# A change to a kernel

A Trainium2 kernel in raw Bass. Each change is traced through the code before it is run; then its result is given, and at the end why.

## The inputs

The reference program's inputs, by name, type and shape:

~~~text
x: float32 [100000, 64]
src: int32 [50000]
dst: int32 [50000]
edge_attr_64: float32 [50000, 64]
L0_gnn_eps: float32 [1]
L1_gnn_W1: float32 [3, 64, 128]
L1_gnn_b1: float32 [3, 128]
L1_gnn_gamma: float32 [3, 128]
L1_gnn_beta: float32 [3, 128]
L1_gnn_W2: float32 [3, 128, 64]
L1_gnn_b2: float32 [3, 64]
L1_gnn_eps: float32 [3]
L2_gnn_WQ: float32 [64, 64]
L2_gnn_bQ: float32 [64]
L2_gnn_WK: float32 [64, 64]
L2_gnn_bK: float32 [64]
L2_gnn_WE: float32 [64, 64]
L2_gnn_bE: float32 [64]
L2_gnn_WV: float32 [64, 64]
L2_gnn_bV: float32 [64]
L3_gnn_W: float32 [64, 128]
L3_gnn_gamma: float32 [64]
L3_gnn_beta: float32 [64]
L3_gnn_running_mean: float32 [64]
L3_gnn_running_var: float32 [64]
~~~

## The kernel

This version passes the check below. Parts that the changes do not touch are left out, as marked.

~~~python
import concourse.bass as bass
from concourse import mybir
from contextlib import ExitStack, contextmanager
FP32 = mybir.dt.float32
INT32 = mybir.dt.int32
BF16 = mybir.dt.bfloat16
FP16 = mybir.dt.float16
ALU = mybir.AluOpType
ACT = mybir.ActivationFunctionType
AX = mybir.AxisListType
P = 128
N_NODES, N_EDGES, D, HID, HEADS = 100000, 50000, 64, 128, 8
CH = 16
CHUNK = P * CH
STEPS = 25
# ... lines 16 to 22 left out
QT = 4
ESTEPS = -(-TILES // (2 * QT))
COLS = 400
# ... lines 26 to 30 left out
WT = 4
NODE_SPLIT = N_EDGES // 400
GROUP = 8
RING_GROUPS = 10
# ... lines 35 to 38 left out
class Stage:
# ... lines 40 to 44 left out
    def sem(self, name):
        self.sems.append(self.nc.alloc_semaphore(name=f"{self.name}_{name}"))
        return self.sems[-1]
    def pair(self, name):
        return [self.sem(f"{name}0"), self.sem(f"{name}1")]
    def sb(self, name, shape, dt=FP32):
        return self.ctx.enter_context(self.nc.sbuf_tensor(f"{self.name}_{name}", shape, dt))
    def ps(self, name, shape):
        return self.ctx.enter_context(self.nc.psum_tensor(f"{self.name}_{name}", shape, FP32))
    def block(self):
        return self.nc.Block()
# ... lines 56 to 60 left out
def wait(eng, sem, value):
    if not (isinstance(value, int) and value <= 0):
        eng.wait_ge(sem, value)
def loop(eng, steps, step, peel_last=False):
    step(0)
    with eng.Fori(1, steps - peel_last) as i:
        step(i)
    if peel_last:
        step(steps - 1)
def chunk(table, c):
    return table[bass.ds(c * CHUNK, CHUNK), :].rearrange("(p j) f -> p j f", p=P)
def flat_chunk(table, c):
    return table[bass.ds(c * CHUNK, CHUNK), :].rearrange("(p j) f -> p (j f)", p=P)
def setup(nc, st, I, C, src_rows, dst_rows):
    stage, loaded, built, turned = (st.sem(x) for x in ("stg_filled", "params_loaded", "consts_built", "turned"))
    rows_loaded, rows_stored, cols_ready = st.sem("rows_loaded"), st.sem("rows_stored"), st.sem("cols_ready")
    var_ready, std_ready, dve_done = st.sem("var_ready"), st.sem("std_ready"), st.sem("dve_done")
    NB = COLS // 4
    rows = [st.sb(f"idx_rows{k}", [NB, 4, P], INT32) for k in range(2)]
# ... lines 80 to 110 left out
    with st.block() as block:
        @block.gpsimd
        def _(pool):
# ... lines 114 to 118 left out
            nc.gpsimd.memset(C["lower"][:, :], 1.0).then_inc(stage, 1)
# ... lines 120 to 129 left out
        def _(sp):
            sp.wait_ge(stage, 9)
            for k, name in enumerate(("src", "dst")):
                whole = I[name][0:full * P].rearrange("(t e) -> t e", e=P)
                sp.dma_start(rows[k][:, 0:3, :], whole[0:3 * NB, :].rearrange("(b t) e -> t b e", b=3)).then_inc(rows_loaded, 16)
                sp.dma_start(rows[k][0:full - 3 * NB, 3, :], whole[3 * NB:full, :]).then_inc(rows_loaded, 16)
                sp.dma_start(rows[k][full - 3 * NB:full - 3 * NB + 1, 3, 0:tail], row1(I[name][full * P:N_EDGES])).then_inc(rows_loaded, 16)
            for to, of in loads:
                sp.dma_start(to, of).then_inc(loaded, 16)
            sp.wait_ge(rows_loaded, 96)
            for k, table in enumerate((src_rows, dst_rows)):
                sp.dma_start(table.rearrange("(b t) e -> t b e", b=4), rows[k][:, :, :]).then_inc(rows_stored, 16)
            sp.wait_ge(rows_stored, 32)
            sp.wait_ge(loaded, 16 * NL)
        @block.tensor
        def _(pe):
            pe.wait_ge(built, 2)
            for k in range(2):
                pe.wait_ge(cols_ready, k + 1)
                for b in range(4):
                    last = nc.tensor.transpose(cols_ps[k][:, b * NB:(b + 1) * NB], rows_f[k][:, b, :], C["iden"][0:NB, 0:NB])
                last.then_inc(turned, 1)
            pe.wait_ge(loaded, 16 * NL)
            nc.tensor.transpose(w3_ps[:, 0:D], w3[:, :], C["iden"][0:D, 0:D]).then_inc(turned, 1)
        @block.vector
        def _(dve):
            dve.wait_ge(rows_loaded, 96)
            for k in range(2):
                nc.vector.tensor_copy(rows_f[k][:, :, :], rows[k][:, :, :]).then_inc(cols_ready, 1)
            for k, name in enumerate(("src", "dst")):
                dve.wait_ge(turned, k + 1)
                nc.vector.tensor_copy(C[name + "_f"][:, :], cols_ps[k][:, 0:COLS])
                nc.vector.tensor_copy(C[name + "_i"][:, :], cols_ps[k][:, 0:COLS])
            dve.wait_ge(stage, 9)
            nc.vector.tensor_copy(C["spare"][:, :], C["spare_i"][:, :])
# ... lines 165 to 168 left out
            nc.vector.tensor_scalar(var, var, BN_EPS, None, ALU.add).then_inc(var_ready, 1)
# ... lines 170 to 174 left out
        def _(act):
            act.wait_ge(var_ready, 1)
            nc.scalar.activation(C["ec"][:, 3 * D:4 * D], C["ec"][:, 3 * D:4 * D], ACT.Sqrt).then_inc(std_ready, 1)
def plan(nc, st, I, C, dst_rows):
    loaded, loaded2, laid, tail, summed, packed = (st.sem(x) for x in ("loaded", "loaded2", "laid", "tail", "summed", "packed"))
    rel_done = st.sem("rel_done")
    NB, W = COLS // 4, WINDOWS
    rows = st.sb("rows", [NB, 4, P], INT32)
# ... lines 183 to 194 left out
    with st.block() as block:
        @block.sync
        def _(sp):
            sp.dma_start(rows[:, :, :], dst_rows.rearrange("(b t) e -> t b e", b=4)).then_inc(loaded, 16)
            sp.dma_start(a[:, :], I["dst"].rearrange("(p j) -> p j", j=COLS)).then_inc(loaded, 16)
            sp.dma_start(b[:, :], I["dst"].rearrange("(p j) -> p j", j=COLS)).then_inc(loaded, 16)
            sp.wait_ge(loaded, 48)
            n = NODE_SPLIT - 1
            sp.dma_start(b[0:n, :], I["dst"][1:1 + n * COLS].rearrange("(p j) -> p j", j=COLS)).then_inc(loaded2, 16)
            sp.dma_start(b[n:n + 1, 0:COLS - 1], I["dst"][1 + n * COLS:N_EDGES].rearrange("(p j) -> p j", p=1)).then_inc(loaded2, 16)
            sp.wait_ge(loaded2, 32)
        @block.gpsimd
        def _(pool):
            nc.gpsimd.iota(thr_i[:, :], pattern=[[WIN, W + 1]], base=0, channel_multiplier=0).then_inc(laid, 1)
            nc.gpsimd.iota(lo_i[:, :], pattern=[[GROUP, CHUNKS], [0, WPC]], base=-GROUP, channel_multiplier=0).then_inc(laid, 1)
            nc.gpsimd.iota(hi_i[:, :], pattern=[[GROUP, CHUNKS], [0, WPC]], base=2 * GROUP - WT, channel_multiplier=0).then_inc(laid, 1)
            nc.gpsimd.iota(C["place_i"][:, :], pattern=[[1, NPP], [NPP, P]], base=0, channel_multiplier=0).then_inc(laid, 1)
        @block.tensor
        def _(pe):
            pe.wait_ge(tail, 12)
            for k in range(8):
                ps = full if k < 4 else begun
                last = nc.tensor.matmul(ps[:, 0:W + 1], C["ones_sq"][0:NB, :], below[k][:, :], start=k % 4 == 0, stop=k % 4 == 3)
            last.then_inc(summed, 1)
            pe.wait_ge(packed, 1)
            nc.tensor.matmul(verdict[:, 0:4], C["ones_sq"][:, :], bad[:, :], start=True, stop=True).then_inc(summed, 1)
        @block.vector
        def _(dve):
# ... lines 223 to 230 left out
            dve.wait_ge(loaded, 48)
# ... lines 232 to 264 left out
            def window_targets(w):
                _, firsts = nc.values_load_multi_w_load_instructions(t0_i[0:1, bass.ds(w, 4)], engines=[mybir.EngineType.DVE], min_val=0, max_val=COLS - WT,
# ... lines 267 to 274 left out
            nc.vector.tensor_tensor(rel, rel, thr_i[:, 0:W].unsqueeze(2).to_broadcast([P, W, WT]), ALU.subtract).then_inc(rel_done, 1)
def window_sum(nc, st, C, base_table, h_table=None, messages=None):
# ... lines 277 to 282 left out
    admitted = st.sem("admitted")
# ... lines 284 to 296 left out
    def ring_part(i, s, part):
        tiles = bass.ds(((2 * i + s) % RING_GROUPS) * GROUP, GROUP)
# ... lines 299 to 304 left out
    with st.block() as block:
        @block.sync
        def _(sp):
            def load(i, s):
                wait(sp, t_stored[s], 16 * i)
                sp.dma_start(base[s][:, :, :], windows(base_table, 2 * i + s)).then_inc(base_loaded[s], 16)
            def step(i, last):
                for s in range(2):
                    wait(sp, t_ready[s], i + 1)
                    sp.dma_start(windows(base_table, 2 * i + s), base[s][:, :, :]).then_inc(t_stored[s], 16)
                    if not last:
                        load(i + 1, s)
            load(0, 0)
            load(0, 1)
            pairs(sp, step)
            for s in range(2):
                sp.wait_ge(t_stored[s], 16 * STEPS)
        @block.gpsimd
        def _(pool):
            def step(i, last):
                for s in range(2):
                    if messages is not None:
                        wait(pool, r_done[s], i)
                        group = messages[bass.ds((2 * i + s) * (GROUP // QT), GROUP // QT), :, :].rearrange("q p f -> p q f")
                        pool.dma_start(raw[s][:, :, :].rearrange("p (q t) f -> p q (t f)", t=QT), group).then_inc(gathered[s], 16)
                        continue
                    wait(pool, idx_ready[s], i + 1)
                    wait(pool, r_done[s], i)
                    nc.gpsimd.sem_inc(admitted, 1)
                    for k in range(GROUP):
                        pool.indirect_dma_start(out=raw[s][:, k, :], out_offset=None, in_=h_table,
                                                in_offset=bass.IndirectOffsetOnAxis(ap=gi[s][:, k:k + 1], axis=0)).then_inc(gathered[s], 16)
            pairs(pool, step)
        @block.scalar
        def _(act):
            def columns(i, s):
                wait(act, gathered[s], GATHERED * i)
                nc.scalar.copy(gi[s][:, :], C["src_i"][:, bass.ds((2 * i + s) * GROUP, GROUP)]).then_inc(idx_ready[s], 1)
            def windows_of(i, s):
                wait(act, hot_ready[1], 2 * i + s - 1)
                nc.scalar.copy(rel[s][:, :], C["rel"][:, bass.ds((2 * i + s) * WPC * WT, WPC * WT)]).then_inc(rel_ready[s], 1)
            def split(i, s):
                wait(act, gathered[s], GATHERED * (i + 1))
                wait(act, hot_used[1], 2 * i + s - 2)
                nc.scalar.copy(ring_part(i, s, 0), raw[s][:, :, :]).then_inc(hi_done[s], 1)
                wait(act, r_done[s], i + 1)
                nc.scalar.copy(ring_part(i, s, 1), rest[s][:, :, :]).then_inc(mid_done[s], 1)
            def step(i, last):
                for s in range(2):
                    if not last and messages is None:
                        columns(i + 1, s)
                    if not (last and s):
                        split(*G1(i, s))
                        windows_of(*G1(i, s))
# ... lines 359 to 365 left out
        def _(dve):
# ... lines 367 to 380 left out
            def combine(i, s):
# ... lines 382 to 384 left out
                nc.vector.tensor_tensor(total, total, agg[s][:, :, 0:D], ALU.add).then_inc(half_added[s], 1)
                wait(dve, half_added[s], i + 1)
                nc.vector.tensor_tensor(total, total, agg[s][:, :, D:2 * D], ALU.add).then_inc(t_ready[s], 1)
            def step(i, last):
                for s in range(2):
                    if not (last and s):
                        remainder(*G1(i, s))
                    one_hot(i, s, 0)
                    if not (last and s):
                        low(*G1(i, s))
                    one_hot(i, s, 1)
                    if s or not (isinstance(i, int) and i == 0):
                        combine(i - 1 + s, 1 - s)
# ... lines 398 to 400 left out
            combine(STEPS - 1, 1)
        @block.tensor
        def _(pe):
            def step(i, last):
                for s in range(2):
# ... lines 406 to 408 left out
                    for r in range(2):
                        wait(pe, hot_ready[r], 2 * i + s + 1)
                        for j in range(HW):
                            w = (2 * i + s) * WPC + r * HW + j
                            _, at = nc.values_load_multi_w_load_instructions(
                                C["ring_off"][0:1, bass.ds(w * WT, WT)], engines=[mybir.EngineType.PE], min_val=0, max_val=RT - 1,
                                skip_runtime_bounds_check_because="the plan takes them modulo the ring")
                            for k in range(NPP):
                                to = agg[s][:, (r * HW + j) * NPP + k, :]
                                for t in range(WT):
                                    ones = hot[r][:, j * WT + t, k * P:(k + 1) * P]
                                    nc.tensor.matmul(to, ones, ring_hm[:, bass.ds(at[t], 1), :], start=t == 0, stop=False)
# ... lines 421 to 464 stand in the diff
                             "std_ready", "rstd_ready", "h_ready", "base_ready", "h_stored", "base_stored"))
    kept = st.pair("kept")
    x = [st.sb(f"x{s}", [P, CH, D]) for s in range(2)]
    xc = [st.sb(f"xc{s}", [P, CH, D]) for s in range(2)]
    sq = [st.sb(f"sq{s}", [P, CH, D]) for s in range(2)]
    h = [st.sb(f"h{s}", [P, CH, D]) for s in range(2)]
# ... lines 471 to 473 left out
    wide = lambda t: t[:, :].unsqueeze(2).to_broadcast([P, CH, D])
    with st.block() as block:
        @block.sync
        def _(sp):
            def step(i):
                for s in range(2):
                    wait(sp, used[s], i)
                    if add_source:
                        wait(sp, kept[s], i)
                    c = 2 * i + s
                    if padded or not isinstance(i, int) or c < NODE_CHUNKS:
                        sp.dma_start(x[s][:, :, :], chunk(source, c)).then_inc(loaded[s], 16)
                    elif c == NODE_CHUNKS:
                        rows = source[c * CHUNK:N_NODES, :].rearrange("(p j) f -> p j f", j=CH)
                        sp.dma_start(x[s][0:NODE_PARTS, :, :], rows).then_inc(loaded[s], 16)
                    else:
                        sp.dma_start(x[s][:, :, :], chunk(source, s)).then_inc(loaded[s], 16)
            loop(sp, STEPS, step, peel_last=True)
        @block.vector
        def _(dve):
            def step(i):
                for s in range(2):
                    wait(dve, loaded[s], 16 * i + 16)
                    wait(dve, h_ready[s], i)
                    nc.vector.tensor_reduce(s1[s][:, :], x[s][:, :, :], AX.X, ALU.add).then_inc(summed[s], 1)
                    wait(dve, summed[s], i + 1)
                    nc.vector.tensor_scalar(mean[s][:, :], s1[s][:, :], 1.0 / D, None, ALU.mult).then_inc(mean_ready[s], 1)
# ... lines 501 to 504 left out
                    nc.vector.sem_inc(used[s], 1)
                for s in range(2):
                    wait(dve, squared[s], i + 1)
                    nc.vector.tensor_reduce(s2[s][:, :], sq[s][:, :, :], AX.X, ALU.add).then_inc(ssum[s], 1)
                    wait(dve, ssum[s], i + 1)
                    nc.vector.tensor_scalar(var[s][:, :], s2[s][:, :], 1.0 / D, LN_EPS, ALU.mult, ALU.add).then_inc(var_ready[s], 1)
                for s in range(2):
# ... lines 512 to 515 left out
                    nc.vector.scalar_tensor_tensor(h[s][:, :, :], xc[s][:, :, :], 0.0, wide(rstd[s]), ALU.max, ALU.mult).then_inc(h_ready[s], 1)
                    if add_source:
                        wait(dve, h_ready[s], i + 1)
                        wait(dve, kept[s], i + 1)
                        nc.vector.scalar_tensor_tensor(base[s][:, :, :], h[s][:, :, :], eps_col, base[s][:, :, :], ALU.mult, ALU.add).then_inc(base_ready[s], 1)
            loop(dve, STEPS, step)
        @block.scalar
        def _(act):
            def step(i):
# ... lines 525 to 527 left out
                for s in range(2) if add_source else ():
                    wait(act, base_stored[s], 16 * i)
                    nc.scalar.copy(base[s][:, :, :], x[s][:, :, :]).then_inc(kept[s], 1)
# ... lines 531 to 533 left out
                for s in range(2):
                    wait(act, h_ready[s], i + 1)
                    act.dma_start(chunk(h_table, 2 * i + s), h[s][:, :, :]).then_inc(h_stored[s], 16)
# ... lines 537 to 543 left out
            for s in range(2):
                act.wait_ge(h_stored[s], 16 * STEPS)
                if base_table is not None:
                    act.wait_ge(base_stored[s], 16 * STEPS)
def batch_stats(nc, st, C, table, l):
    loaded, used = st.pair("t_loaded"), st.pair("t_used")
    added, summed, tail = st.pair("added"), st.sem("summed"), st.sem("tail")
    zeroed, mm, std_ready = st.sem("zeroed"), st.sem("mm"), st.sem("std_ready")
# ... lines 552 to 556 left out
    cols = st.sb("cols", [P, 8])
# ... lines 558 to 561 left out
    with st.block() as block:
        @block.sync
        def _(sp):
            def step(i):
                for s in range(2):
                    wait(sp, used[s], i)
                    wait(sp, added[s], i)
                    sp.dma_start(t[s][:, :], flat_chunk(table, 2 * i + s)).then_inc(loaded[s], 16)
            loop(sp, STEPS, step)
        @block.tensor
        def _(pe):
            nc.tensor.matmul(gram[:, 0:P], C["zeros"][:, :], C["zeros"][:, :], start=True, stop=False)
            def step(i):
                for s in range(2):
                    wait(pe, loaded[s], 16 * i + 16)
                    c = 2 * i + s
                    n = P if not isinstance(i, int) or c < NODE_CHUNKS else NODE_PARTS if c == NODE_CHUNKS else 0
                    for q in range(CH // 2) if n else ():
                        two = t[s][0:n, q * PAIR:(q + 1) * PAIR]
                        last = nc.tensor.matmul(gram[:, 0:P], two, two, start=False, stop=False)
                    if n:
                        last.then_inc(used[s], 1)
# ... lines 584 to 596 left out
        def _(dve):
# ... lines 598 to 605 left out
            def step(i):
                for s in range(2):
                    c = 2 * i + s
                    n = P if not isinstance(i, int) or c < NODE_CHUNKS else NODE_PARTS if c == NODE_CHUNKS else 0
                    if n:
                        wait(dve, loaded[s], 16 * i + 16)
                        wait(dve, added[s], i)
                        nc.vector.tensor_tensor(acc[s][0:n, :], acc[s][0:n, :], t[s][0:n, :], ALU.add).then_inc(added[s], 1)
# ... lines 614 to 637 left out
        def _(act):
            act.wait_ge(tail, 8)
            nc.scalar.activation(cols[:, 2:3], cols[:, 2:3], ACT.Sqrt).then_inc(std_ready, 1)
def mlp(nc, st, C, table, l, h_table=None, base_table=None, eps_col=None, residual=None, out=None):
    final = out is not None
    loaded, t_used = st.pair("t_loaded"), st.pair("t_used")
    x_loaded, x_used = st.pair("x_loaded"), st.pair("x_used")
    y_stored, b_stored, y_ready, b_ready = st.pair("y_stored"), st.pair("b_stored"), st.pair("y_ready"), st.pair("b_ready")
    units = lambda n: [[st.sem(f"{n}{s}{r}") for r in range(2)] for s in range(2)]
    turned, tt_ready, hid_ps_ready, hid_ready, y_ps_ready, y_done = (
        units(n) for n in ("turned", "tt_ready", "hid_ps_ready", "hid_ready", "y_ps_ready", "y_done"))
    high_ready, rest_ready, middle_ready, low_ready, w2_split = (*(units(n) for n in ("high_ready", "rest_ready", "middle_ready", "low_ready")), st.sem("w2_split"))
# ... lines 650 to 661 left out
    w1, w2, b2 = C["w1"][l], C["w2"][l], C["b2"][l]
    PAIR, HALF = 2 * D, CHW // 2
    UNITS = [(s, r) for s in range(2) for r in range(2)]
    with st.block() as block:
        @block.sync
        def _(sp):
            def step(i):
# ... lines 669 to 677 stand in the diff
            def turn(i, s, r):
                wait(pe, loaded[s], 16 * i + 16)
                wait(pe, tt_ready[1 - s][r], i + s)
                for q in range(4):
                    lo = r * HALF + q * PAIR
                    last = nc.tensor.transpose(t_ps[r][:, q * P:(q + 1) * P], t[s][:, lo:lo + PAIR], C["iden"][:, :])
                last.then_inc(turned[s][r], 1)
# ... lines 685 to 700 left out
            def step(i, first, last):
                for k, (s, r) in enumerate(UNITS):
                    if k < 3:
                        turn(i, *UNITS[k + 1])
                    elif not last:
                        turn(i + 1, *UNITS[0])
                    hidden(i, s, r)
                    if k > 1:
                        output(i, *UNITS[k - 2])
                    elif not first:
                        output(i - 1, *UNITS[k + 2])
# ... lines 712 to 720 left out
        def _(act):
            def relu(i, s, r):
                wait(act, hid_ps_ready[s][r], i + 1)
                wait(act, low_ready[1 - s][r], i + s)
                for e in range(2):
                    last = nc.scalar.activation(hid[r][:, e, :], hid_ps[r][e][:, :], ACT.Relu, bias=C["bn_shift"][:, 0:1], scale=C["bn_scale"][:, 0:1])
                last.then_inc(hid_ready[s][r], 1)
            def split(i, s, r):
                wait(act, hid_ready[s][r], i + 1)
                wait(act, y_ps_ready[1 - s][r], i + s)
                nc.scalar.copy(hid_part[r][0][:, :, :], hid[r][:, :, :]).then_inc(high_ready[s][r], 1)
                wait(act, rest_ready[s][r], i + 1)
                nc.scalar.copy(hid_part[r][1][:, :, :], hid[r][:, :, :]).then_inc(middle_ready[s][r], 1)
            def step(i):
                for s, r in UNITS:
                    relu(i, s, r)
                    split(i, s, r)
            loop(act, STEPS, step)
        @block.vector
        def _(dve):
# ... lines 741 to 751 left out
            def finish(i, s, r):
                wait(dve, y_ps_ready[s][r], i + 1)
                half = slice(r * HALF, (r + 1) * HALF)
                if final:
                    wait(dve, x_loaded[s], 16 * i + 16)
                elif r == 0:
                    wait(dve, b_stored[s], 16 * i)
                if r == 0:
                    wait(dve, y_stored[s], 16 * i)
                yh = y[s][:, half]
                nc.vector.tensor_tensor(yh.rearrange("p (k f) -> p k f", f=D), y_ps[r][:, :].rearrange("p (k f) -> p k f", f=D),
                                        b2[:, :].unsqueeze(1).to_broadcast([P, 8, D]), ALU.add).then_inc(y_done[s][r], 1)
                if final:
                    wait(dve, y_done[s][r], i + 1)
                    nc.vector.tensor_tensor(b[s][:, half], yh, b[s][:, half], ALU.add).then_inc(b_ready[s], 1)
                else:
                    wait(dve, y_done[s][r], i + 1)
                    nc.vector.tensor_scalar(b[s][:, half], yh, eps_col, None, ALU.mult).then_inc(b_ready[s], 1)
            def step(i, first, last):
                for k, (s, r) in enumerate(UNITS):
                    if k < 3:
                        evict(i, *UNITS[k + 1])
                    elif not last:
                        evict(i + 1, *UNITS[0])
                    split(i, s, r)
                    if k > 1:
                        finish(i, *UNITS[k - 2])
                    elif not first:
                        finish(i - 1, *UNITS[k + 2])
# ... lines 781 to 789 left out
            evict(0, *UNITS[0])
            step(0, True, False)
            with dve.Fori(1, STEPS - 1) as i:
                step(i, False, False)
            step(STEPS - 1, False, True)
            finish(STEPS - 1, *UNITS[2])
# ... lines 796 to 810 stand in the diff
                    pool.wait_ge(b_stored[s], 16 * STEPS)
def edges(nc, st, C, kind, h_table, base_table, rows_dram, gather_cols, target, edge_attr=None, messages=None):
    scatters = messages is None
    K = len(gather_cols)
    WIDE = K * D
    gathered = [st.pair(f"gathered_{name}") for name in gather_cols]
    admitted = st.sem("admitted")
    scattered, g_idx, s_idx = st.pair("scattered"), st.pair("gather_idx"), st.pair("scatter_idx")
    rows_loaded, eq_ready, merged_ps, merged_ready = (st.pair(x) for x in ("rows_loaded", "eq_ready", "merged_ps", "merged_ready"))
    msg_stored, zeros_stored = st.pair("msg_stored"), st.sem("zeros_stored")
    if scatters:
# ... lines 822 to 827 stand in the diff
    gi = [[st.sb(f"gi{s}{g}", [P, QT], INT32) for g in range(K)] for s in range(2)]
    tiles = lambda c: bass.ds(c * QT, QT)
    if K == 2:
        turned, gt_ready, prod_ps, read, act_in, act_out, msg_ready, worked = (
            st.pair(x) for x in ("turned", "gt_ready", "prod_ps", "prod_read", "act_in", "act_out", "msg_ready", "worked"))
        GT = [st.sb(f"GT{s}", [P, QT * P]) for s in range(2)]
# ... lines 834 to 838 left out
    if kind == "attention":
        scored = st.pair("scored")
        ea_loaded, et_ready = st.pair("ea_loaded"), st.pair("et_ready")
# ... lines 842 to 849 left out
    if kind == "conv":
        diff_ready = st.pair("diff_ready")
# ... lines 852 to 854 left out
    with st.block() as block:
        @block.sync
        def _(sp):
            def attributes(i, s):
                wait(sp, turned[s], i)
                first = (2 * i + s) * QT
                if not isinstance(i, int):
                    sp.dma_start(ea[s][:, :, :], edge_attr[bass.ds(first * P, QT * P), :].rearrange("(t p) f -> p t f", p=P)).then_inc(ea_loaded[s], 16 * QT)
# ... lines 863 to 868 left out
            def load(i, s):
                if scatters:
                    wait(sp, eq_ready[s], i)
                    sp.dma_start(rows[s][:, :, :], rows_dram[tiles(2 * i + s), :].rearrange("(a t) e -> a t e", a=1).partition_broadcast(P)).then_inc(rows_loaded[s], 16)
                if kind == "attention":
                    attributes(i, s)
            def store(i, s):
                wait(sp, msg_ready[s], i + 1)
                sp.dma_start(messages[bass.ds(2 * i + s, 1), :, :].rearrange("a p f -> p (a f)"), msg[s][:, :, :].rearrange("p t f -> p (t f)")).then_inc(msg_stored[s], 16)
            def step(i):
                for s in range(2):
                    load(i, s)
                    if not scatters and (s or not (isinstance(i, int) and i == 0)):
                        store(i - 1 + s, 1 - s)
# ... lines 883 to 893 left out
        def _(pool):
            def gather(i, s, k):
# ... lines 896 to 899 left out
                for g in range(K):
                    pool.indirect_dma_start(out=G[s][:, k, g * D:(g + 1) * D], out_offset=None, in_=h_table,
                                            in_offset=bass.IndirectOffsetOnAxis(ap=gi[s][g][:, k:k + 1], axis=0)).then_inc(gathered[g][s], 16)
            def scatter(i, s, k):
                if k == 0:
                    wait(pool, s_idx[s], i + 1)
                    wait(pool, merged_ready[s], i + 1)
                    wait(pool, scattered[1 - s], 16 * QT * (i + s))
                else:
                    wait(pool, scattered[s], 16 * (QT * i + k))
                nc.gpsimd.sem_inc(admitted, 1)
                pool.indirect_dma_start(out=base_table, out_offset=bass.IndirectOffsetOnAxis(ap=si[s][:, k:k + 1], axis=0),
                                        in_=merged[s][:, k, :], in_offset=None, compute_op=ALU.add).then_inc(scattered[s], 16)
            for k in range(QT):
                gather(0, 0, k)
            def step(i):
                for s in range(2):
                    if not scatters:
                        for k in range(QT):
                            gather(i + s, 1 - s, k)
                        continue
                    for k in range(QT):
                        gather(i + s, 1 - s, k)
                        if s or not (isinstance(i, int) and i == 0):
                            scatter(i - 1 + s, 1 - s, k)
            loop(pool, ESTEPS, step)
            for k in range(QT) if scatters else ():
                scatter(ESTEPS - 1, 1, k)
            for s in range(2) if scatters else ():
                pool.wait_ge(scattered[s], 16 * QT * ESTEPS)
            for g in range(K):
                pool.wait_ge(gathered[g][0], 16 * QT * (ESTEPS + 1))
        @block.scalar
        def _(act):
            def gather_columns(i, s):
                wait(act, g_free[s], i)
# ... lines 936 to 944 stand in the diff
                nc.scalar.copy(GT[s][:, :], gt_ps[:, :]).then_inc(gt_ready[s], 1)
                if kind == "attention":
                    nc.scalar.copy(ET[s][:, :], et_ps[:, 0:2 * P]).then_inc(et_ready[s], 1)
            gather_columns(0, 0)
            if K == 2:
                gather_columns(0, 1)
            def step(i):
                for s in range(2):
                    if K == 1:
                        gather_columns(i + s, 1 - s)
# ... lines 955 to 963 stand in the diff
                    if kind == "conv":
                        nc.scalar.activation(sg[s][:, :, :], z[s][:, :, :], ACT.Sigmoid).then_inc(act_out[s], 1)
            loop(act, ESTEPS, step)
        @block.tensor
        def _(pe):
            def merge(i, s):
                wait(pe, eq_ready[s], i + 1)
                wait(pe, merged_ready[s], i)
                if K == 2:
# ... lines 973 to 975 left out
                for k in range(QT):
                    last = nc.tensor.matmul(m_ps[s][:, k * D:(k + 1) * D], eq[s][:, k, :], msg[s][:, k, :], start=True, stop=True)
                last.then_inc(merged_ps[s], 1)
            def turn(i, s):
                wait(pe, gt_ready[1 - s], i + s)
                if kind == "attention":
                    for g in range(K):
# ... lines 983 to 1006 left out
            def step(i):
                for s in range(2):
                    if K == 2:
                        turn(i, s)
                        products(i, s)
                    if scatters:
                        merge(i, s)
            loop(pe, ESTEPS, step)
        @block.vector
        def _(dve):
            def equal(i, s):
                wait(dve, rows_loaded[s], 16 * i + 16)
# ... lines 1019 to 1024 stand in the diff
                nc.vector.tensor_copy(merged[s][:, :, :].rearrange("p t f -> p (t f)"), m_ps[s][:, 0:QT * D]).then_inc(merged_ready[s], 1)
            def msg_free(i, s):
                wait(dve, *((merged_ps[s], i) if scatters else (msg_stored[s], 16 * i)))
            def attention(i, s):
                wait(dve, prod_ps[s], i + 1)
                bias = C["kvqe_b"]
                for x in range(2):
                    nc.vector.tensor_tensor(kvq[s][:, 2 * x:2 * x + 2, :], kvq_ps[x][:, 0:6 * D].rearrange("p (t f) -> p t f", t=2),
                                            bias[:, 0:3 * D].unsqueeze(1).to_broadcast([P, 2, 3 * D]), ALU.add)
                    last = nc.vector.tensor_tensor(ee[s][:, x:QT:2, :], e_ps[x][:, 0:2 * D].rearrange("p (t f) -> p t f", t=2),
                                                   bias[:, 3 * D:4 * D].unsqueeze(1).to_broadcast([P, 2, D]), ALU.add)
# ... lines 1036 to 1038 left out
                nc.vector.tensor_tensor(q, kvq[s][:, :, 0:D], q, ALU.mult).then_inc(worked[s], 1)
                wait(dve, worked[s], 2 * i + 1)
                nc.vector.scalar_tensor_tensor(ee[s][:, :, :], q, float((D // HEADS) ** -0.5), ee[s][:, :, :], ALU.mult, ALU.mult).then_inc(worked[s], 1)
                wait(dve, worked[s], 2 * i + 2)
                nc.vector.tensor_reduce(score[s][:, :], ee[s][:, :, :].rearrange("p t (h d) -> p (t h) d", h=HEADS), AX.X, ALU.add).then_inc(scored[s], 1)
# ... lines 1044 to 1047 left out
                for k in range(QT):
                    last = nc.vector.tensor_tensor(msg[s][:, k, :].rearrange("p (h d) -> p h d", h=HEADS),
                                                   kvq[s][:, k, D:2 * D].rearrange("p (h d) -> p h d", h=HEADS),
                                                   ex[s][:, k * HEADS:(k + 1) * HEADS].unsqueeze(2).to_broadcast([P, HEADS, D // HEADS]), ALU.mult)
                last.then_inc(msg_ready[s], 1)
            def difference(i, s):
                for g in range(K):
                    wait(dve, gathered[g][s], 16 * QT * (i + 1))
                nc.vector.tensor_tensor(G[s][:, :, D:2 * D], G[s][:, :, D:2 * D], G[s][:, :, 0:D], ALU.subtract).then_inc(diff_ready[s], 1)
            def convolution(i, s):
                wait(dve, prod_ps[s], i + 1)
                row = lambda k: C["ec"][:, k * D:(k + 1) * D].unsqueeze(1).to_broadcast([P, QT, D])
                nc.vector.tensor_tensor(z[s][:, :, :], z_ps[:, 0:QT * D].rearrange("p (t f) -> p t f", t=QT), row(0), ALU.subtract).then_inc(read[s], 1)
                wait(dve, read[s], i + 1)
                nc.vector.tensor_tensor(z[s][:, :, :], z[s][:, :, :], row(1), ALU.mult).then_inc(worked[s], 1)
                wait(dve, worked[s], i + 1)
                nc.vector.tensor_tensor(z[s][:, :, :], z[s][:, :, :], row(2), ALU.add).then_inc(act_in[s], 1)
                wait(dve, act_out[s], i + 1)
                msg_free(i, s)
                nc.vector.tensor_tensor(msg[s][:, :, :], z[s][:, :, :], sg[s][:, :, :], ALU.mult).then_inc(msg_ready[s], 1)
            def step(i):
                for s in range(2):
                    if scatters:
                        equal(i, s)
                    if kind == "attention":
                        attention(i, s)
                    if kind == "conv":
# ... lines 1075 to 1080 stand in the diff
    ctx = ExitStack()
    with ctx:
        sb = lambda name, shape, dt=FP32: ctx.enter_context(nc.sbuf_tensor(name, shape, dt))
        table = lambda name: nc.dram_tensor(name, (ROWS, D), FP32, kind="Internal").ap()
        h_table, sum_table, x_table = table("h_table"), table("sum_table"), table("x_table")
        messages = nc.dram_tensor("messages", (COLS // QT, P, QT * D), FP32, kind="Internal").ap()
        src_rows, dst_rows = (nc.dram_tensor(n, (COLS, P), INT32, kind="Internal").ap() for n in ("src_rows", "dst_rows"))
        C = {n: sb(n, [P, P]) for n in ("iden", "lower", "zeros", "ones_sq")}
# ... lines 1089 to 1095 stand in the diff
        C["bn"] = sb("bn", [P, 12])
        C["bn_scale"], C["bn_shift"] = sb("bn_scale", [P, 1]), sb("bn_shift", [P, 1])
        C["eps1"] = sb("eps1", [P, 4])
        C["we"], C["kvq"], C["kvqe_b"] = sb("we", [P, D]), sb("kvq", [P, 3 * D]), sb("kvqe_b", [P, 4 * D])
        C["w3"], C["ec"] = sb("w3", [P, D]), sb("ec", [P, 4 * D])
        eps = lambda k: C["eps1"][:, k:k + 1]
        names = (f"stage{n}" for n in range(99))
        def run(f, *a, **k):
            with Stage(nc, next(names)) as st:
                f(nc, st, *a, **k)
        run(setup, I, C, src_rows, dst_rows)
# ... lines 1107 to 1113 stand in the diff
            else:
# ... lines 1115 to 1122 stand in the diff
            for l in range(3):
                sum_edges(sum_table, general)
                run(batch_stats, C, sum_table, l)
                if l < 2:
                    run(mlp, C, sum_table, l, h_table=h_table, base_table=sum_table, eps_col=eps(l + 2))
                else:
                    run(mlp, C, sum_table, l, residual=x_table, out=out)
            run(layernorm, C, out, h_table)
            run(edges, C, "attention", h_table, out, dst_rows, ["src", "dst"], "dst", edge_attr=I["edge_attr_64"], messages=None if general else messages)
            if not general:
                run(window_sum, C, out, messages=messages)
            run(layernorm, C, out, h_table)
            run(edges, C, "conv", h_table, out, src_rows, ["src", "dst"], "src")
            nc.all_engine_barrier()
        unfit = nc.values_load(C["unfit"][0:1, 0:1], min_val=0, max_val=1 << 20)
        with nc.If(unfit == 0):
            program(general=False)
        with nc.Else():
            program(general=True)
_INS = ["x", "src", "dst", "edge_attr_64", "L0_gnn_eps", "L1_gnn_W1", "L1_gnn_b1", "L1_gnn_gamma", "L1_gnn_beta",
# ... lines 1143 to 1145 left out
def kernel(**inputs):
# ... lines 1147 to 1150 left out
    arrays, I = {}, {}
    for name in _INS:
        a = _np.ascontiguousarray(inputs[name])
        arrays[f"in_{name}"] = a
        I[name] = nc.dram_tensor(f"in_{name}", a.shape, mybir.dt.from_np(a.dtype), kind="ExternalInput").ap()
# ... lines 1156 to 1159 left out
~~~

## The check

Each version is built for the chip and then run in the instruction-level simulator with its race detector on. The run must end, and the outputs must be finite and agree with the reference within bounds. A version can fail by a data race, a semaphore race, a deadlock, NaN or inf, wrong values, a read of memory that it has not written, or a refusal by the build. The simulator fills memory that was never written with NaN and refuses most reads of bytes that still belong to an earlier tile. The race detector takes semaphore waits and drains, with what follows from them, as order. Queue order serves between TensorE's matmuls and transposes, except in the row-tile case below; on another engine it does not order a compute instruction's write after an earlier compute instruction's read, whatever the distance. It also counts as data races, when nothing orders them, two engines on one PSUM bank and 32-partition quadrant, reads included; two matmuls from different row tiles of one tiling mode into one bank and quadrant; and two Pool instructions in which different Q7 cores both read or both write the same 16 partitions, the cores being counted from each operand's start partition. A wait on an engine's compute instruction covers its earlier compute instructions. Most reads of SBUF or PSUM bytes last written under another tensor's name are refused, padding included.

## Change 1, to the kernel above

~~~diff
--- before.py
+++ after.py
@@ -421,44 +421,6 @@
                                     mm = nc.tensor.matmul(to[:, D:2 * D], ones, ring_l[:, bass.ds(at[t], 1), :], start=False, stop=t == WT - 1)
                         mm.then_inc(hot_used[r], 1)
             pairs(pe, step)
-def duplicates(nc, st, C, rows_dram, name):
-    loaded, equal, masked, counted, used = (st.pair(x) for x in ("rows_loaded", "equal", "masked", "counted", "rows_used"))
-    done = st.sem("scatter_cols")
-    rows = [st.sb(f"row_bc{s}", [P, QT, P], INT32) for s in range(2)]
-    eq = [st.sb(f"eq{s}", [P, QT, P]) for s in range(2)]
-    count = st.sb("count", [P, COLS])
-    dist = st.sb("dist", [P, COLS])
-    with st.block() as block:
-        @block.sync
-        def _(sp):
-            def step(i):
-                for s in range(2):
-                    wait(sp, used[s], i)
-                    sp.dma_start(rows[s][:, :, :], rows_dram[bass.ds((2 * i + s) * QT, QT), :].rearrange("(a t) e -> a t e", a=1).partition_broadcast(P)).then_inc(loaded[s], 16)
-            loop(sp, COLS // QT // 2, step)
-        @block.vector
-        def _(dve):
-            def step(i):
-                for s in range(2):
-                    cols = C[name + "_f"][:, bass.ds((2 * i + s) * QT, QT)].unsqueeze(2).to_broadcast([P, QT, P])
-                    wait(dve, loaded[s], 16 * i + 16)
-                    wait(dve, counted[s], i)
-                    nc.vector.tensor_tensor(eq[s][:, :, :], rows[s][:, :, :], cols, ALU.is_equal).then_inc(used[s], 1)
-                for s in range(2):
-                    wait(dve, used[s], i + 1)
-                    nc.vector.tensor_tensor(eq[s][:, :, :], eq[s][:, :, :], C["lower"][:, :].unsqueeze(1).to_broadcast([P, QT, P]), ALU.mult).then_inc(masked[s], 1)
-                for s in range(2):
-                    wait(dve, masked[s], i + 1)
-                    nc.vector.tensor_reduce(count[:, bass.ds((2 * i + s) * QT, QT)], eq[s][:, :, :], AX.X, ALU.add).then_inc(counted[s], 1)
-            loop(dve, COLS // QT // 2, step)
-            for s in range(2):
-                dve.wait_ge(counted[s], COLS // QT // 2)
-            nc.vector.tensor_scalar(count[:, :], count[:, :], 0.0, None, ALU.is_gt).then_inc(done, 1)
-            nc.vector.tensor_scalar(dist[:, :], C[name + "_f"][:, :], -1.0, C["spare"][:, 0:1], ALU.mult, ALU.add).then_inc(done, 1)
-            dve.wait_ge(done, 2)
-            nc.vector.tensor_tensor(dist[:, :], dist[:, :], count[:, :], ALU.mult).then_inc(done, 1)
-            dve.wait_ge(done, 3)
-            nc.vector.tensor_tensor(C["scatter_" + name][:, :], dist[:, :], C[name + "_f"][:, :], ALU.add)
 def layernorm(nc, st, C, source, h_table, base_table=None, eps_col=None, add_source=False):
     loaded, used, summed, mean_ready, centred, squared, ssum, var_ready, std_ready, rstd_ready, h_ready, base_ready, h_stored, base_stored = (
         st.pair(x) for x in ("x_loaded", "x_used", "summed", "mean_ready", "centred", "squared", "ssum", "var_ready",
@@ -669,9 +631,6 @@
                 for s in range(2):
                     wait(sp, t_used[s], 2 * i)
                     sp.dma_start(t[s][:, :], flat_chunk(table, 2 * i + s)).then_inc(loaded[s], 16)
-                    if final:
-                        wait(sp, y_stored[s], 16 * i)
-                        sp.dma_start(b[s][:, :], flat_chunk(residual, 2 * i + s)).then_inc(x_loaded[s], 16)
             loop(sp, STEPS, step)
         @block.tensor
         def _(pe):
@@ -796,15 +755,22 @@
             finish(STEPS - 1, *UNITS[3])
         @block.gpsimd
         def _(pool):
+            def residual_rows(i, s):
+                pool.dma_start(b[s][:, :], flat_chunk(residual, 2 * i + s)).then_inc(x_loaded[s], 16)
             def step(i):
                 for s in range(2):
                     wait(pool, b_ready[s], 2 * i + 2)
                     if final:
                         pool.dma_start(flat_chunk(out, 2 * i + s), b[s][:, :]).then_inc(y_stored[s], 16)
+                        if not isinstance(i, int) or i + 1 < STEPS:
+                            wait(pool, y_stored[s], 16 * (i + 1))
+                            residual_rows(i + 1, s)
                     else:
                         pool.dma_start(flat_chunk(h_table, 2 * i + s), y[s][:, :]).then_inc(y_stored[s], 16)
                         pool.dma_start(flat_chunk(base_table, 2 * i + s), b[s][:, :]).then_inc(b_stored[s], 16)
-            loop(pool, STEPS, step)
+            for s in range(2) if final else ():
+                residual_rows(0, s)
+            loop(pool, STEPS, step, peel_last=True)
             for s in range(2):
                 pool.wait_ge(y_stored[s], 16 * STEPS)
                 if not final:
@@ -822,6 +788,9 @@
         rows = [st.sb(f"row_bc{s}", [P, QT, P], INT32) for s in range(2)]
         eq = [st.sb(f"eq{s}", [P, QT, P]) for s in range(2)]
         si = [st.sb(f"si{s}", [P, QT], INT32) for s in range(2)]
+        before = [st.sb(f"before{s}", [P, QT, P]) for s in range(2)]
+        count, dist = ([st.sb(f"{x}{s}", [P, QT]) for s in range(2)] for x in ("count", "dist"))
+        masked, counted, placed = (st.pair(x) for x in ("masked", "counted", "placed"))
         merged = [st.sb(f"merged{s}", [P, QT, D]) for s in range(2)]
         m_ps = [st.ps(f"m_ps{s}", [P, 512]) for s in range(2)]
     G = [st.sb(f"G{s}", [P, QT, WIDE]) for s in range(2)]
@@ -936,9 +905,6 @@
                 for g, name in enumerate(gather_cols):
                     last = nc.scalar.copy(gi[s][g][:, :], C[name + "_i"][:, tiles(2 * i + s)])
                     last.then_inc(g_idx[s], 1) if g == K - 1 else None
-            def scatter_columns(i, s):
-                wait(act, scattered[s], 16 * QT * i)
-                nc.scalar.copy(si[s][:, :], C["scatter_" + target][:, tiles(2 * i + s)]).then_inc(s_idx[s], 1)
             def turned_rows(i, s):
                 wait(act, turned[s], i + 1)
                 wait(act, prod_ps[s], i)
@@ -955,9 +921,6 @@
                     if K == 2:
                         turned_rows(i, s)
                         gather_columns(i + 1, s)
-                    if scatters:
-                        scatter_columns(i, s)
-                    if K == 2:
                         wait(act, act_in[s], i + 1)
                     if kind == "attention":
                         nc.scalar.activation(ex[s][:, :], score[s][:, :], ACT.Exp).then_inc(act_out[s], 1)
@@ -1019,6 +982,20 @@
                 wait(dve, merged_ps[s], i)
                 cols = C[target + "_f"][:, tiles(2 * i + s)].unsqueeze(2).to_broadcast([P, QT, P])
                 nc.vector.tensor_tensor(eq[s][:, :, :], rows[s][:, :, :], cols, ALU.is_equal).then_inc(eq_ready[s], 1)
+            def scatter_rows(i, s):
+                col = C[target + "_f"][:, tiles(2 * i + s)]
+                wait(dve, eq_ready[s], i + 1)
+                nc.vector.tensor_tensor(before[s][:, :, :], eq[s][:, :, :], C["lower"][:, :].unsqueeze(1).to_broadcast([P, QT, P]), ALU.mult).then_inc(masked[s], 1)
+                wait(dve, masked[s], i + 1)
+                nc.vector.tensor_reduce(count[s][:, :], before[s][:, :, :], AX.X, ALU.add).then_inc(counted[s], 1)
+                wait(dve, counted[s], i + 1)
+                nc.vector.tensor_scalar(count[s][:, :], count[s][:, :], 0.0, None, ALU.is_gt).then_inc(placed[s], 1)
+                nc.vector.tensor_scalar(dist[s][:, :], col, -1.0, C["spare"][:, 0:1], ALU.mult, ALU.add).then_inc(placed[s], 1)
+                wait(dve, placed[s], 3 * i + 2)
+                nc.vector.tensor_tensor(dist[s][:, :], dist[s][:, :], count[s][:, :], ALU.mult).then_inc(placed[s], 1)
+                wait(dve, placed[s], 3 * i + 3)
+                wait(dve, scattered[s], 16 * QT * i)
+                nc.vector.tensor_tensor(si[s][:, :], dist[s][:, :], col, ALU.add).then_inc(s_idx[s], 1)
             def evict(i, s):
                 wait(dve, merged_ps[s], i + 1)
                 wait(dve, scattered[s], 16 * QT * i)
@@ -1075,6 +1052,7 @@
                         difference(i, s)
                         convolution(i, s)
                     if scatters:
+                        scatter_rows(i, s)
                         evict(i, s)
             loop(dve, ESTEPS, step)
 def build(nc, I, out, stop=None):
@@ -1089,7 +1067,7 @@
         C["ones"] = sb("ones", [P, 2])
         C["spare_i"], C["spare"] = sb("spare_i", [P, 1], INT32), sb("spare", [P, 1])
         for n in ("src", "dst"):
-            C[n + "_f"], C[n + "_i"], C["scatter_" + n] = sb(n + "_f", [P, COLS]), sb(n + "_i", [P, COLS], INT32), sb("scatter_" + n, [P, COLS], INT32)
+            C[n + "_f"], C[n + "_i"] = sb(n + "_f", [P, COLS]), sb(n + "_i", [P, COLS], INT32)
         C["w1"] = [sb(f"w1_{l}", [P, HID]) for l in range(3)]
         C["w2"] = [sb(f"w2_{l}", [HID, D]) for l in range(3)]
         C["b2"] = [sb(f"b2_{l}", [P, D]) for l in range(3)]
@@ -1107,7 +1085,6 @@
         C["place_i"], C["place"] = sb("place_i", [P, WIN], INT32), sb("place", [P, WIN], FP16)
         C["rel"], C["ring_off"], C["unfit"] = sb("rel", [P, WINDOWS * WT]), sb("ring_off", [1, WINDOWS * WT], INT32), sb("unfit", [1, 1], INT32)
         run(plan, I, C, dst_rows)
-        run(duplicates, C, src_rows, "src")
         def sum_edges(table, general):
             if general:
                 run(edges, C, "sum", h_table, table, dst_rows, ["src"], "dst")
@@ -1115,8 +1092,6 @@
                 run(window_sum, C, table, h_table=h_table)
         def program(general):
             nc.all_engine_barrier()
-            if general:
-                run(duplicates, C, dst_rows, "dst")
             run(layernorm, C, I["x"], h_table, x_table, eps(0), add_source=True)
             sum_edges(x_table, general)
             run(layernorm, C, x_table, h_table, sum_table, eps(1))
~~~

### Trace

1. The diff in order.
 - `duplicates` goes: its buffers rows, eq, count and dist, with its semaphores.
 - mlp `sync`: the final-mode wait on `y_stored[s]` and the residual load into `b[s]` go.
 - mlp `gpsimd`: `residual_rows` loads `b[s]`, two loads come before the loop, one per `s` comes in each step but the last, after `y_stored`, and `peel_last=True` is set.
 - edges allocation: `before` [128,4,128] x2, `count` and `dist` [128,4] x2, and semaphore pairs masked, counted, placed.
 - edges ACT: `scatter_columns` and its call go; the `act_in` wait joins the first `K == 2` block.
 - edges DVE: `scatter_rows` is added and called before `evict`.
 - build: `C["scatter_*"]` and both duplicates runs go.

2. mlp trips. Pool first issues `residual_rows(0, 0)` and `(0, 1)`, so each `x_loaded[s]` reaches 16. `loop` runs step(0), Fori 1..23, then step(24). In step 0, after `b_ready[s] >= 2` the out store goes out, `y_stored[s] >= 16` is waited, and residual 1 is loaded, giving x_loaded 32. At i=12 the load is for trip 13 and `y_stored >= 208` precedes it. At i=23 it is for trip 24, chunks 48 and 49; 50*2048 = 102400 rows, the same chunks as before. At i=24 the value is an int, 25 < 25 is false, and no load is made. Total x_loaded is 400, which matches DVE's last `wait(dve, x_loaded[s], 16 * i + 16)`.

3. Can the residual load overwrite `b[s]` while the store reads it, given that both are on the Pool queue? The Trainium skill's DMA page says DMAs on one queue are not ordered and that the full completion increment is what orders them. `wait(pool, y_stored[s], 16 * (i + 1))` stands exactly between the two, and the store itself follows both `b_ready` increments. DVE reads and writes `b[s]` only after x_loaded. All three accesses form a chain.

4. Can that chain stall? Pool at i blocks on the store of s=0, which needs no engine, then on `b_ready[1] >= 2i+2`. DVE's finish(i,1,r) needs x_loaded[1] = 16i+16, issued one trip back, and `y_stored[1] >= 16i`, from trip i-1. finish(i+1,0,0) needs x_loaded[0], issued before Pool moves to s=1. SP now waits only on `t_used`, so it can run ahead only as far as t allows. There is no cycle. For semaphore races: the next increment of x_loaded[s] follows b_ready, which follows DVE's x_loaded wait; the next y_stored increment follows b_ready of that trip, hence DVE's y_stored wait. Neither wait can be met by a wrong increment.

5. Removed waits in mlp: the SP wait on y_stored guarded only `b[s]`. The `t[s]` load keeps its own `t_used` wait. In non-final mode the Pool tuple is empty and step has the old stores; only the peel differs.

6. edges `scatter_rows`, inputs. `eq[s]` is written by `equal(i, s)`, which increments eq_ready to i+1; the DVE wait on that value precedes the read. `C["lower"]` and `C["spare"]` come from setup, and `C[target + "_f"]` too. For conv the target is src with src_rows, for sum and attention dst with dst_rows, matching what duplicates took.

7. Values. Old: dist = (spare - f) * (count > 0), then + f into int32. The new four instructions compute the same on a [128,4] slice. Tiles covered: 50000/128 gives 391, ESTEPS is 49, hence 392 tiles, within 400.

8. Read-after-write inside the function: mult to reduce is closed by `masked >= i+1`; reduce to is_gt by `counted >= i+1`. is_gt and the dist op bring placed to 3i+2: i=0 gives 2, the product gives 3; i=1 gives 5 then 6; i=48 gives 146 then 147. The waits `3 * i + 2` and `3 * i + 3` match.

9. Write-after-read between trips. `equal(i+1,s)` writes eq after the mult at i, which DVE waited for through masked; PE's read is closed by `wait(dve, merged_ps[s], i)`. `before` is rewritten after counted was waited. `count` is rewritten after its last reader, the product, waited as placed 3i+3. What about `dist[s]`, whose last reader is the si add? That add increments only `s_idx[s]`, which DVE never waits on. However, scatter_rows(i+1,s) opens with `wait(dve, eq_ready[s], i + 2)` in effect, and that increment belongs to equal(i+1,s), issued on DVE after the si add of trip i. A wait on an engine's compute instruction covers its earlier compute instructions, so dist is ordered.

10. `si[s]` is read by the four scatters of trip i-1; `wait(dve, scattered[s], 16 * QT * i)` (64 at i=1, 3072 at i=48) stands before the write. Pool waits `s_idx[s] >= i+1` before scatter k=0. The next s_idx increment follows scattered, which follows Pool's wait, so no semaphore race.

11. Deadlock in edges: DVE now waits scattered at 64i just ahead of `evict`, which had the same wait. Between the two points nothing is signalled that Pool needs for trip i-1: scatter(i-1,s) needs s_idx and merged_ready of i-1, both incremented already. gather(i,s) needs indices from ACT, whose work for that gather precedes its dependence on this scatter_rows; ACT has in fact lost a wait. With K == 2, PE's merge(i,s) needs eq_ready and msg, both earlier on DVE. Nothing closes into a loop.

12. ACT removal: the scattered wait guarded the si write. `gather_columns` keeps `wait(act, g_free[s], i)`; the definition of g_free is left out. The `act_in` wait remains before Exp and Sigmoid. With K == 1 no act_in wait existed before either.

13. Non-scatter attention: the new tensors sit under `if scatters:`, and the call too, so no undefined name is touched.

14. Removed stage before `nc.values_load(C["unfit"]...)`: the plan stage now directly precedes it. Setup's rows and columns already pass to plan over the block end; its own lines are left out. The same holds for plan's writes.

15. Operands: all on DVE, SBUF, start partition 0, [P,1] fp32 pointer scalar, fp32 reduce output. Growth is 4 KiB plus small tiles in edges, with 3200 bytes of constants removed. Semaphores in edges grow by six, to roughly fifty of the 256 on the core, of which some are reserved.

16. Weighing: no fault was met. The riskiest new access is the rewrite of `dist[s]` after the unwaited si add, closed by the eq_ready wait that opens the next trip; next is the residual load over `b[s]`, closed by the y_stored wait. The forecast is a pass, with the unseen g_free and block-end lines as the remaining doubt.

Verdict before the run: it passes the check (chance of passing: 88 in 100).

### Result

The version passed the check.

## Why change 1 passed

A near version produced NaN or inf:

~~~text
NonfiniteError: x_table has 131072 nan elements, 100%
~~~

From that version to this one:

~~~diff
--- before.py
+++ after.py
@@ -1093,6 +1093,5 @@
         def program(general):
             nc.all_engine_barrier()
-            if general:
-                run(layernorm, C, I["x"], h_table, x_table, eps(0), add_source=True)
+            run(layernorm, C, I["x"], h_table, x_table, eps(0), add_source=True)
             sum_edges(x_table, general)
             run(layernorm, C, x_table, h_table, sum_table, eps(1))
~~~

The easiest place to break is the `program(general)` hunk. It removes `if general:` together with `run(duplicates, C, dst_rows, "dst")`. The `run(layernorm, C, I["x"], h_table, x_table, eps(0), add_source=True)` below it has to stay unconditional, because it fills both `h_table` and `x_table`.

The near version puts that layernorm under `if general:`. With `general=False` neither table has a writer before `sum_edges(x_table, general)`. That calls `window_sum`, whose `sp.dma_start(base[s][:, :, :], windows(base_table, 2 * i + s))` reads `x_table`. The message reports 131072 NaN elements, 100%: 2048 rows of 64, the size of one chunk. That first base load is the likely read, since `windows` is left out. The deciding rule comes from the check: memory never written holds NaN.

The moved work holds too. `wait(pool, y_stored[s], 16 * (i + 1))` separates the store of `b[s]` from the next residual load; by the Trainium skill's DMA page, queue order would not. The rewrite of `dist[s]` follows `wait(dve, eq_ready[s], i + 1)` of the next trip, whose increment comes from a DVE instruction issued after the `si[s]` add. Dropping either wait is not run.

On a chip. No chip run of this version is shown, and a pass in the simulator leaves that open.

The trace in hindsight. Steps 3, 9 and 10 decided the forecast, closing the rewrites of `b[s]`, `dist[s]` and `si[s]` with printed waits. The recount agrees: 16 * 25 = 400 for `x_loaded`, 3 * 48 + 3 = 147 for `placed`, 64 * 48 = 3072 for `scattered`.

Step 1 lists the removed duplicates runs, but no step asks whether the call under the deleted `if general:` stays unconditional, the point the near version breaks. Steps 12 and 14 leaned on left-out lines, `g_free` and the block end; the pass settles both doubts only for the simulator and the branch that ran.

To carry over. When a change deletes a conditional block just above a call that initialises tables, check in each branch (here `general` true and false) that every DRAM table still has a writer before its first read.
